# A change to a kernel

A Trainium2 kernel in raw Bass. Each change is traced through the code before it is run; then its result is given, and at the end why.

## The inputs

From the reference program:

~~~python
kernel_name = 'mk_pixart_resid_d1_seqx_r8_e7ac68'
~~~

The reference program's inputs, by name, type and shape:

~~~text
x: float32 [32, 128, 128]
ctx_1024: float32 [32, 128, 128]
condB_pt: float32 [32]
_lenS2: int32 [32]
L0_xcond_W_a: float32 [128, 128]
L0_xcond_W_c: float32 [128, 256]
L0_ffn_W_gate: float32 [128, 8]
L0_ffn_W_in: float32 [8, 128, 512]
L0_ffn_b_in: float32 [8, 512]
L0_ffn_W_out: float32 [8, 512, 128]
L0_ffn_b_out: float32 [8, 128]
~~~

## The kernel

This version passes the check below. Parts that the changes do not touch are left out, as marked.

~~~python
import numpy as np
import concourse.bass as bass
from concourse import mybir
from contextlib import ExitStack
F32 = mybir.dt.float32
BF16 = mybir.dt.bfloat16
I32 = mybir.dt.int32
U32 = mybir.dt.uint32
U8 = mybir.dt.uint8
ALU = mybir.AluOpType
ACT = mybir.ActivationFunctionType
AX = mybir.AxisListType.X
P = 128
NB = 32
GB = 4
NG = NB // GB
NH = 2
HB = NB // NH
HG = NG // NH
E = 8
K = 2
M = 512
MC = M // P
T = NB * K + E - 1
FIRST = -(-(HB * P * K - E * (P - 1)) // P)
T0 = HB * K + E
ROW = 132
TOKEN, SECOND = P, P + 1
NROWS = NB * P * K
SKIP = 65536.0
UN = 12
LT = 6
NX = 6
WPC = 4
FILLS = 3
AHEAD = 6
DB = 2
EPS = 1e-5
WINDOW = 16.0
DEV_POW = 128.0
def build(nc, x, ctx_in, pt, lens, w_a, w_c, w_gate, w_in, b_in, w_out, b_out, out):
    slots = nc.dram_tensor("slots", [T * P, ROW], F32, kind="Internal").ap()
    eout = nc.dram_tensor("eout", [NROWS, P], F32, kind="Internal").ap()
    mask_d = nc.dram_tensor("mask_d", [NB, P], U8, kind="Internal").ap()
    gauss_d = nc.dram_tensor("gauss_d", [NB, P], F32, kind="Internal").ap()
    with ExitStack() as es:
        def sb(name, shape, dt=F32):
            return es.enter_context(nc.sbuf_tensor(name, shape, dt))
        def sem(name):
            return es.enter_context(nc.semaphore(name))
        bank = [es.enter_context(nc.psum_tensor(f"bank{i}", [P, 512], F32)) for i in range(8)]
        p_encT = p_G = bank[0]
        p_xnT, p_V, p_log, p_S, p_alT, p_O, p_xmT = bank[1], bank[2], bank[3], bank[4], bank[5], bank[6], bank[7]
        p_rank, p_cnt = bank[3][:, P:P + HB * E], bank[3][:, P + HB * E:P + HB * E + E]
        p_binT = bank[7]
        p_H, p_xT, p_Y = [bank[0], bank[1]], [bank[7], bank[4]], [bank[6], bank[2]]
        ident = sb("ident", [P, P])
        tri = sb("tri", [P, P], BF16)
        ones_b = sb("ones_b", [P, P], BF16)
        neg = sb("neg", [P, 512])
        mhalf, epsc, mone = sb("mhalf", [P, GB]), sb("epsc", [P, GB]), sb("mone", [P, GB])
        zero = sb("zero", [P, 1])
        revidx = sb("revidx", [P, E])
        caps = sb("caps", [P, 16])
        ones8 = sb("ones8", [P, E])
        tilei = sb("tilei", [P, T])
        filler = sb("filler", [P, ROW])
        wa, wc = sb("wa", [P, P]), sb("wc", [P, 2 * P])
        waT, wcT = sb("waT", [P, P]), sb("wcT", [P, 2, P])
        wg = sb("wg", [P, E])
        wi, wo = sb("wi", [P, E * M]), sb("wo", [P, E * M])
        bin_r, binT = sb("bin_r", [E * MC, P]), sb("binT", [P, E * MC])
        boutb = sb("boutb", [P, E * P])
        ptc, lenc, lenf = sb("ptc", [NB, 1]), sb("lenc", [NB, 1], I32), sb("lenf", [NB, 1])
        idx = sb("idx", [NB, P])
        w_lo, w_hi = sb("w_lo", [NB, 1]), sb("w_hi", [NB, 1])
        below, dist, dist2 = sb("below", [NB, P]), sb("dist", [NB, P]), sb("dist2", [NB, P])
# ... lines 78 to 94 left out
        idle_v, idle_p, idle_a, idle_q = sb("idle_v", [1, 4]), sb("idle_p", [1, 1]), sb("idle_a", [1, 1]), sb("idle_q", [1, 1])
        r1, r2, r3 = (sb(n, [P, HB, E]) for n in ("r1", "r2", "r3"))
        oh1, oh2 = sb("oh1", [P, HB, E]), sb("oh2", [P, HB, E])
        cnt = sb("cnt", [P, HB, E], BF16)
        m1, m2, k1, k2 = (sb(n, [P, HB]) for n in ("m1", "m2", "k1", "k2"))
        md, me, mw = (sb(n, [P, HB]) for n in ("md", "me", "mw"))
        wt = sb("wt", [P, K, NB])
        nexp, cover = sb("nexp", [P, E]), sb("cover", [P, E, 16])
# ... lines 103 to 105 left out
        ends = sb("ends", [P, 3, E])
        pos, over = sb("pos", [P, HB, E]), sb("over", [P, HB, E])
        slotf, slot = sb("slotf", [P, K, HB]), sb("slot", [P, K, NB], U32)
        ecmp, eraw = sb("ecmp", [P, T - FIRST, 3 * E]), sb("eraw", [P, T])
        eidf, eidi = sb("eidf", [P, T]), sb("eidi", [P, T], I32)
# ... lines 111 to 117 left out
        part = xm
        yb = sb("yb", [P, HG, GB * K, P])
        s_par, s_wg, s_win, s_wst, s_wo = sem("s_par"), sem("s_wg"), sem("s_win"), sem("s_wst"), sem("s_wo")
        s_x = [sem(f"s_x{a}") for a in range(2)]
        s_enc = [sem(f"s_enc{a}") for a in range(2)]
        s_winb = [sem(f"s_winb{a}") for a in range(2)]
        s_wi, s_bin = sem("s_wi"), sem("s_bin")
        s_bias = sem("s_bias")
        s_fill = [sem(f"s_fill{h}") for h in range(NH)]
        s_scat = [sem(f"s_scat{h}") for h in range(NH)]
        s_xin = [sem(f"s_xin{a}") for a in range(UN)]
        s_yst = [sem(f"s_yst{a}") for a in range(UN)]
        s_yb = [sem(f"s_yb{a}") for a in range(HG)]
        s_y0 = sem("s_y0")
        s_out, s_out0 = sem("s_out"), sem("s_out0")
        s_cst, s_id, s_fil2 = sem("s_cst"), sem("s_id"), sem("s_fil2")
        s_w1, s_w2, s_w3, s_g = sem("s_w1"), sem("s_w2"), sem("s_w3"), sem("s_g")
        s_wT, s_wTc = sem("s_wT"), sem("s_wTc")
        s_bT, s_bTc = sem("s_bT"), sem("s_bTc")
        names = ("st1 mv1 ve1 rs1 mr1 nb1 xn st2 mv2 ve2 rs2 xm row Tenc encc Txn xnc G Gc V Vc S msk nmx exp rinv al "
                 "Tal alc O tanh x1 Txm xmc gate logc").split()
        q = {n: sem("q_" + n) for n in names}
        s_cnt, s_rank, s_rkc, s_slot = sem("s_cnt"), sem("s_rank"), sem("s_rkc"), sem("s_slot")
        s_r, s_ra, s_rp, s_route = sem("s_r"), sem("s_ra"), sem("s_rp"), sem("s_route")
        t_xT, t_xc, t_wi, t_up, t_pre, t_gelu = (sem("t_" + n) for n in "xT xc wi up pre gelu".split())
        t_down, t_y, t_dst = (sem("t_" + n) for n in "down y dst".split())
        s_idle, s_rows = sem("s_idle"), sem("s_rows")
        s_f1, s_ft, s_tfree, s_f2 = sem("s_f1"), sem("s_ft"), sem("s_tfree"), sem("s_f2")
        ov = out.rearrange("n q h -> q n h")
        block = es.enter_context(nc.Block())
        def wait(eng, s, value):
            if not (isinstance(value, int) and value <= 0):
                eng.wait_ge(s, value)
        def apart(eng, cell=0):
            if eng is nc.vector:
                nc.vector.memset(idle_v[:, cell:cell + 1], 0.0)
            else:
                nc.gpsimd.tensor_tensor(idle_p[:, :], mhalf[0:1, 0:1], mhalf[0:1, 0:1], ALU.add).then_inc(s_idle, 1)
        def live(k, r, d, n, u):
            v = r + d
            kk, rr = k + v // u, v % u
            return kk, rr, (not isinstance(kk, int)) or 0 <= kk * u + rr < n
        turns = (T - 2 * UN - 1) // UN
        def tile_loop(eng, step, late=None):
            for u in range(2 * UN - 1):
                step(u // UN, u % UN)
            last = turns if late else 1 + turns
            with eng.Fori(1, last) as k:
                for r in range(UN - 1, 2 * UN - 1):
                    step(k + r // UN, r % UN)
            for i, u in enumerate(range(UN - 1 + last * UN, T + 3)):
                step(u // UN, u % UN)
                if late and i < HG * LT:
                    late(i // LT, i % LT)
        @block.sync
        def _(sp):
            def load_x(k, a):
                g = 2 * k + a
                wait(sp, s_x[a], 16 * k)
                sp.dma_start(xs[:, bass.ds(GB * g, GB), :],
                             x[bass.ds(GB * g, GB)].rearrange("b q h -> q b h")).then_inc(s_x[a], 16)
            def load_ctx(k, a):
                g = 2 * k + a
                wait(sp, q["Tenc"], g - 1)
                sp.dma_start(enc[:, a], ctx_in[bass.ds(GB * g, GB)].rearrange("b l h -> l b h")).then_inc(s_enc[a], 16)
            def load_window(k, a):
                g = 2 * k + a
                wait(sp, q["al"], g - 1)
                sp.dma_start(mk[:, a].rearrange("p b l -> p (b l)"),
                             mask_d[bass.ds(GB * g, GB), :].rearrange("b l -> (b l)").partition_broadcast(P)
                             ).then_inc(s_winb[a], 16)
                sp.dma_start(gs[:, a].rearrange("p b l -> p (b l)"),
                             gauss_d[bass.ds(GB * g, GB), :].rearrange("b l -> (b l)").partition_broadcast(P)
                             ).then_inc(s_winb[a], 16)
            def copy_rows(k, a):
                g = 2 * k + a
                sp.wait_ge(q["xm"], g + 1)
                sp.dma_start(rows[:, bass.ds(GB * g, GB), 0:P], xm[:, a]).then_inc(s_rows, 16)
                sp.wait_ge(s_rows, 16 * (g + 1))
            load_x(0, 0)
            load_ctx(0, 0)
            sp.dma_start(wa[:, :], w_a).then_inc(s_par, 16)
            sp.dma_start(wc[:, :], w_c).then_inc(s_par, 16)
            sp.dma_start(ptc[:, :], pt.rearrange("(b o) -> b o", o=1)).then_inc(s_win, 16)
            sp.dma_start(lenc[:, :], lens.rearrange("(b o) -> b o", o=1)).then_inc(s_win, 16)
            load_x(0, 1)
            load_ctx(0, 1)
            sp.dma_start(wg[:, :], w_gate).then_inc(s_wg, 16)
            sp.dma_start(bin_r[:, :], b_in.rearrange("e (c m) -> (e c) m", m=P)).then_inc(s_bin, 16)
            sp.wait_ge(s_g, 2)
            sp.dma_start(mask_d, mask[:, :]).then_inc(s_wst, 16)
            sp.dma_start(gauss_d, gauss[:, :]).then_inc(s_wst, 16)
            sp.wait_ge(s_wst, 32)
            load_window(0, 0)
            load_x(1, 0)
# ... lines 213 to 218 left out
            def step(k, r):
                kk, a, ok = live(k, r, 2, NG, 2)
                if ok:
                    load_ctx(kk, a)
                kk, a, ok = live(k, r, 1, NG, 2)
                if ok:
                    load_window(kk, a)
                kk, a, ok = live(k, r, 3, NG, 2)
                if ok:
                    load_x(kk, a)
                kk, a, ok = live(k, r, -2, NG, 2)
                if ok:
                    copy_rows(kk, a)
            step(1, 0)
            with sp.Fori(1, 2) as k:
                step(k, 1)
                step(k + 1, 0)
            for st in range(5, NG + 2):
                step(st // 2, st % 2)
            def load_tile(k, a):
                t = UN * k + a
                wait(sp, t_xT, t - UN + 1)
                wait(sp, t_dst, t - UN + 1)
                sp.dma_start(xin[a][:, :], slots[bass.ds(t * P, P), :]).then_inc(s_xin[a], 16)
            sp.wait_ge(s_scat[0], 16 * K * HB)
            for t in range(FIRST):
                load_tile(t // UN, t % UN)
            sp.wait_ge(s_scat[1], 16 * K * HB)
            k0 = FIRST // UN + 1
            for t in range(FIRST, k0 * UN):
                load_tile(t // UN, t % UN)
            with sp.Fori(k0, T // UN) as k:
                for r in range(UN):
                    load_tile(k, r)
            ey = eout.rearrange("(p n) d -> p (n d)", p=P)
            ev = eout.rearrange("(p n) d -> p n d", p=P)
            yb0 = yb.rearrange("p a n d -> p (a n d)")
            def load_y0(g):
                wait(sp, s_y0, 16 * g)
                n = GB * K * P
                sp.dma_start(yb0[:, bass.ds(n * g, n)], ey[:, bass.ds(n * g, n)]).then_inc(s_y0, 16)
            for a in range(UN):
                sp.wait_ge(s_yst[a], 16 * len(range(a, T0, UN)))
            for i, t in enumerate(range(T // UN * UN, T)):
                if i % 3 == 0:
                    load_y0(i // 3)
                load_tile(t // UN, t % UN)
            for g0, g1 in ((0, HG - 2), (HG - 2, HG - 1)):
                sp.wait_ge(s_tfree, g1 + 1)
                sp.dma_start(ov[:, GB * g0:GB * g1, :], xs[:, GB * g0:GB * g1, :]).then_inc(s_out0, 16)
            sp.wait_ge(s_tfree, HG + 1)
            for a in range(UN):
                sp.wait_ge(s_yst[a], 16 * len(range(a, T, UN)))
            for g in range(HG, NG):
                sp.dma_start(yb[:, g - HG], ev[:, GB * K * g:GB * K * (g + 1), :]).then_inc(s_yb[g - HG], 16)
            sp.dma_start(ov[:, GB * (HG - 1):HB, :], xs[:, GB * (HG - 1):HB, :]).then_inc(s_out0, 16)
            for g in range(HG, NG):
                sp.wait_ge(s_f2, g - HG + 1)
                sp.wait_ge(s_tfree, g + 2)
                sp.dma_start(ov[:, GB * g:GB * (g + 1), :], xs[:, GB * g:GB * (g + 1), :]).then_inc(s_out, 16)
            sp.wait_ge(s_out0, 48)
            sp.wait_ge(s_out, 16 * HG)
        @block.gpsimd
        def _(pool):
# ... lines 283 to 306 left out
            def rstd(mv, ve, rs, a, s_mv, s_ve, s_rs, n):
                pool.wait_ge(s_mv, n)
                g.tensor_tensor(ve[:, a], mv[:, a, :, 1], epsc[:, :], ALU.add).then_inc(s_ve, 1)
                pool.wait_ge(s_ve, n)
                g.tensor_tensor(rs[:, a], ve[:, a], mhalf[:, :], ALU.pow).then_inc(s_rs, 1)
            def rstd1(kk, a):
                n = 2 * kk + a + 1
                rstd(mv1, ve1, rs1, a, q["mv1"], q["ve1"], q["rs1"], n)
                pool.wait_ge(q["rs1"], n)
                g.tensor_tensor(mr1[:, a], mv1[:, a, :, 0], rs1[:, a], ALU.mult).then_inc(q["mr1"], 1)
                pool.wait_ge(q["mr1"], n)
                g.tensor_tensor(nb1[:, a], mr1[:, a], mone[:, :], ALU.mult).then_inc(q["nb1"], 1)
            def step(k, r, first=None, then=None):
                kk, a, ok = live(k, r, 2, NG, 2)
                if ok:
                    rstd1(kk, a)
                if first:
                    first()
                kk, a, ok = live(k, r, -1, NG, 2)
                if ok:
                    rstd(mv2, ve2, rs2, a, q["mv2"], q["ve2"], q["rs2"], 2 * kk + a + 1)
                if then:
                    then()
            def scatter(h, n0, n1):
                for n in range(n0, n1):
                    for j in range(K):
                        g.indirect_dma_start(slots, bass.IndirectOffsetOnAxis(ap=slot[:, j, n:n + 1], axis=0),
                                             rows[:, n, :], None).then_inc(s_scat[h], 16)
            rstd1(0, 0)
            rstd1(0, 1)
            step(0, 0)
            step(0, 1)
            with pool.Fori(1, 3) as k:
                step(k, 0)
                step(k, 1)
            def first_rows():
                pool.wait_ge(s_fill[0], 16 * FILLS)
                pool.wait_ge(s_slot, 1)
                pool.wait_ge(s_rows, 16 * HG)
                scatter(0, 0, 2)
            step(3, 0, first_rows)
            step(3, 1, lambda: scatter(0, 2, 5))
            step(4, 0, lambda: scatter(0, 5, 8))
            scatter(0, 8, HB)
            pool.wait_ge(s_fill[1], 16 * FILLS)
            pool.wait_ge(s_slot, 2)
            pool.wait_ge(s_rows, 16 * NG)
            def store_y(k, r):
                kk, a, ok = live(k, r, -3, T, UN)
                if not ok:
                    return
                t = UN * kk + a
                pool.wait_ge(t_y, t + 1)
                pool.wait_ge(t_dst, t + 1)
                if not isinstance(t, int):
                    pool.wait_ge(s_idle, t - t0 + 1)
                    apart(nc.gpsimd)
                g.indirect_dma_start(eout, bass.IndirectOffsetOnAxis(ap=dst[a][:, :], axis=0), ys[a][:, :], None,
                                     bounds_check=NROWS - 1, oob_is_err=False).then_inc(s_yst[a], 16)
            t0 = 0
            for i in range(HB):
                scatter(1, HB + i, HB + i + 1)
                for _ in range(0 if i < AHEAD else 1 + (i % 3 > 0)):
                    store_y((t0 + 3) // UN, (t0 + 3) % UN)
                    t0 += 1
            while t0 % UN:
                store_y((t0 + 3) // UN, (t0 + 3) % UN)
                t0 += 1
            apart(nc.gpsimd)
            g.tensor_tensor(idle_q[:, :], mhalf[0:1, 0:1], mhalf[0:1, 0:1], ALU.add).then_inc(s_tfree, 1)
            def add_parts(gr, b0, i):
                pool.wait_ge(s_f1, GB * (gr + 1) - b0)
                pool.wait_ge(s_ft, gr + 1)
                xg = xs[:, bass.ds(GB * gr + b0, GB - b0), :]
                g.tensor_tensor(xg, xg, part[:, i, b0:GB, :], ALU.add).then_inc(s_tfree, 1)
            first = T // UN - 1
            with pool.Fori(t0 // UN, first) as k:
                for r in range(UN):
                    store_y(k + (r + 3) // UN, (r + 3) % UN)
            for t in range(UN * first, T):
                store_y((t + 3) // UN, (t + 3) % UN)
                gr, i = divmod(t - UN * first, LT)
                if gr < HG - 1 and i == 0:
                    add_parts(gr, 0, 0)
            add_parts(HG - 1, 0, 0)
            for gr in range(HG, NG):
                add_parts(gr, DB, gr % 2)
        @block.scalar
        def _(act):
            sc = nc.scalar
            def fill(h, i):
                lo, hi = (0, T0) if h == 0 else (T0, T)
                t0, t1 = lo + (hi - lo) * i // FILLS, lo + (hi - lo) * (i + 1) // FILLS
                act.dma_start(slots[t0 * P:t1 * P, :].rearrange("(p j) d -> p j d", p=P),
                              filler[:, :].unsqueeze(1).to_broadcast([P, t1 - t0, ROW])).then_inc(s_fill[h], 16)
            def load_wi(i):
                n = E // WPC
                act.dma_start(wi[:, bass.ds(i * n * M, n * M)].rearrange("p (e m) -> p e m", e=n),
                              w_in[bass.ds(i * n, n)].rearrange("e d m -> d e m")).then_inc(s_wi, 16)
            def load_wo(i):
                n = E // WPC
                act.dma_start(wo[:, i * n * M:(i + 1) * n * M].rearrange("p (ec d) -> p ec d", d=P),
                              w_out[i * n:(i + 1) * n].rearrange("e (c m) d -> m (e c) d", m=P)).then_inc(s_wo, 16)
            act.wait_ge(s_wT, 3)
            for c in range(3):
                sc.activation(waT[:, :] if c == 0 else wcT[:, c - 1, :], bank[1][:, c * P:(c + 1) * P],
                              ACT.Copy).then_inc(s_wTc, 1)
            act.wait_ge(s_w3, 1)
            sc.activation(gauss[:, :], dist2[:, :], ACT.Exp, scale=-1.0 / DEV_POW).then_inc(s_g, 1)
            def evac(dst_ap, src, s_in, s_done, n):
                act.wait_ge(s_in, n)
                sc.activation(dst_ap, src.rearrange("p (b c) -> p b c", b=GB), ACT.Copy).then_inc(s_done, 1)
            def norm1(kk, a, b0=0, b1=GB):
                g = 2 * kk + a
                if b0 == 0:
                    act.wait_ge(q["nb1"], g + 1)
                for b in range(b0, b1):
                    ins = sc.activation(xn[:, a, b, :], xs[:, bass.ds(GB * g + b, 1), :].squeeze(1), ACT.Identity,
                                        scale=rs1[:, a, b:b + 1], bias=nb1[:, a, b:b + 1])
                if b1 == GB:
                    ins.then_inc(q["xn"], 1)
            def step(k, r, tokens_last=False):
                k0, a0, ok0 = live(k, r, 0, NG, 2)
                k1, a1, ok1 = live(k, r, -1, NG, 2)
                k2, a2, ok2 = live(k, r, -2, NG, 2)
                kf, af, okf = live(k, r, 1, NG, 2)
                kn, an, okn = live(k, r, 2, NG, 2)
                g0, g1, g2, gf = 2 * k0 + a0, 2 * k1 + a1, 2 * k2 + a2, 2 * kf + af
                if ok1:
                    evac(alT[:, :, :], p_alT[:, :], q["Tal"], q["alc"], g1 + 1)
                if okf:
                    evac(encT[:, :, :], p_encT[:, :], q["Tenc"], q["encc"], gf + 1)
                if ok0:
                    act.wait_ge(q["nmx"], g0 + 1)
                    for b in range(GB):
                        ins = sc.activation(ex[:, b, :], p_S[:, b * P:(b + 1) * P], ACT.Exp, bias=nmax[:, a0, b:b + 1],
                                            accum_out=ssum[:, a0, b:b + 1])
                    ins.then_inc(q["exp"], 1)
                if ok1:
                    act.wait_ge(q["O"], g1 + 1)
                    sc.activation(p_O[:, :], p_O[:, :], ACT.Tanh).then_inc(q["tanh"], 1)
                if okf:
                    evac(xnT[:, af], p_xnT[:, :], q["Txn"], q["xnc"], gf + 1)
                if ok2 and not tokens_last:
                    evac(xmT[:, :, :], p_xmT[:, :], q["Txm"], q["xmc"], g2 + 1)
                if okf:
                    evac(Gs[:, :, :], p_G[:, :], q["G"], q["Gc"], gf + 1)
                if okn:
                    norm1(kn, an, 0, 1)
                if okf:
                    evac(Vs[:, af], p_V[:, :], q["V"], q["Vc"], gf + 1)
                if ok2 and tokens_last:
                    evac(xmT[:, :, :], p_xmT[:, :], q["Txm"], q["xmc"], g2 + 1)
                if okn:
                    norm1(kn, an, 1, 2)
                if ok2:
                    act.wait_ge(q["gate"], g2 + 1)
                    sc.activation(logits[:, bass.ds(GB * g2, GB), :],
                                  p_log[:, 0:GB * E].rearrange("p (b e) -> p b e", b=GB), ACT.Copy).then_inc(q["logc"], 1)
                if okn:
                    norm1(kn, an, 2, GB)
            def gate_exp(h):
                act.wait_ge(s_ra, h + 1)
                sc.activation(me[:, :], md[:, :], ACT.Exp).then_inc(s_rp, 1)
            evac(encT[:, :, :], p_encT[:, :], q["Tenc"], q["encc"], 1)
# ... lines 472 to 476 left out
            step(0, 0)
            act.wait_ge(s_bT, 1)
            sc.activation(binT[:, :], p_binT[:, 0:E * MC], ACT.Copy).then_inc(s_bTc, 1)
            step(0, 1)
            act.wait_ge(s_fil2, 2)
            fill(0, 0)
            fill(0, 1)
            with act.Fori(1, 3) as k:
                step(k, 0)
                load_wi(2 * k - 2)
                step(k, 1)
                load_wi(2 * k - 1)
            fill(0, 2)
            load_wo(0)
            step(3, 0, tokens_last=True)
            gate_exp(0)
            for i in range(FILLS):
                fill(1, i)
            load_wo(1)
            step(3, 1)
            load_wo(2)
            load_wo(3)
            step(4, 0)
            act.dma_start(boutb[:, :], b_out.rearrange("e m -> (e m)").partition_broadcast(P)).then_inc(s_bias, 16)
            step(4, 1)
            gate_exp(1)
            act.wait_ge(s_rp, 2)
            sc.activation(idle_a[:, :], me[0:1, 0:1], ACT.Gelu)
            def copy_x(t, a):
                act.wait_ge(t_xT, t + 1)
                sc.activation(xT[a % 2][:, :], p_xT[a % 2][:, 0:P], ACT.Copy).then_inc(t_xc, 1)
            def tile_step(k, r):
                kk, a, ok = live(k, r, 2, T, UN)
                if ok:
                    copy_x(UN * kk + a, a)
                kk, a, ok = live(k, r, 0, T, UN)
                if ok:
                    t = UN * kk + a
                    act.wait_ge(t_pre, t + 1)
                    wait(act, t_down, t - 2)
                    sc.activation(hid[a % 3][:, :, :], pre[a % 2][:, :, :], ACT.Gelu).then_inc(t_gelu, 1)
            def scale_y(g, b, y, i):
                n = GB * g + b
                w = wt[:, 1, n:n + 1] if isinstance(n, int) else wt[:, 1, bass.ds(n, 1)]
                return sc.activation(part[:, i, b, :], y, ACT.Copy, scale=w)
            def late(g, i):
                if i == 0:
                    act.wait_ge(s_y0, 16 * (g + 1))
                    act.wait_ge(s_tfree, g + 1)
                if i < GB:
                    ins = scale_y(g, i, yb[:, :, K * i + 1, :][:, g, :], 0)
                    if i == GB - 1:
                        ins.then_inc(s_ft, 1)
            copy_x(0, 0)
            copy_x(1, 1)
            tile_loop(act, tile_step, late)
            for g in range(HG, NG):
                act.wait_ge(s_yb[g - HG], 16)
                act.wait_ge(s_tfree, max(g, HG + 1))
                for b in range(DB, GB):
                    ins = scale_y(g, b, yb[:, g - HG, K * b + 1, :], g % 2)
                ins.then_inc(s_ft, 1)
        @block.vector
        def _(dve):
            v = nc.vector
            def window():
                dve.wait_ge(s_win, 32)
                dve.wait_ge(s_cst, 1)
                v.tensor_copy(lenf[:, :], lenc[:, :]).then_inc(s_w1, 1)
                v.tensor_scalar(w_lo[:, :], ptc[:, :], -WINDOW, 0.0, ALU.add, ALU.max).then_inc(s_w1, 1)
                v.tensor_scalar(dist[:, :], idx[:, :], ptc[:, :], None, ALU.subtract).then_inc(s_w1, 1)
                dve.wait_ge(s_w1, 3)
                v.tensor_scalar(w_hi[:, :], ptc[:, :], WINDOW, lenf[:, :], ALU.add, ALU.min).then_inc(s_w2, 1)
                v.tensor_tensor(dist2[:, :], dist[:, :], dist[:, :], ALU.mult).then_inc(s_w3, 1)
                v.tensor_scalar(below[:, :], idx[:, :], w_lo[:, :], None, ALU.is_lt).then_inc(s_w2, 1)
                dve.wait_ge(s_w2, 2)
                v.tensor_scalar(above[:, :], idx[:, :], w_hi[:, :], None, ALU.is_gt).then_inc(s_w2, 1)
                dve.wait_ge(s_w2, 3)
                v.tensor_tensor(mask[:, :], above[:, :], below[:, :], ALU.max).then_inc(s_g, 1)
            def stats(src, st, mv, a, s_st, s_mv, n):
                for b in range(GB):
                    ins = v.bn_stats(st[:, a, b, :], src(b))
                ins.then_inc(s_st, 1)
                dve.wait_ge(s_st, n)
                apart(nc.vector, 2 if st is st1 else 3)
                for b in range(GB):
                    ins = v.bn_aggr(mv[:, a, b, :], st[:, a, b, :])
                ins.then_inc(s_mv, 1)
            def normalise(dstf, src, mv, rs, a, s_rs, s_done, n):
                dve.wait_ge(s_rs, n)
                for b in range(GB):
                    ins = v.tensor_scalar(dstf(b), src(b), mv[:, a, b, 0:1], rs[:, a, b:b + 1], ALU.subtract, ALU.mult)
                ins.then_inc(s_done, 1)
            def xsrc(g):
                return lambda b: xs[:, bass.ds(GB * g + b, 1), :].squeeze(1) if not isinstance(g, int) else xs[:, GB * g + b, :]
            def stats1(kk, a):
                g = 2 * kk + a
                dve.wait_ge(s_x[a], 16 * (kk + 1))
                stats(xsrc(g), st1, mv1, a, q["st1"], q["mv1"], g + 1)
            def step(k, r, more=lambda i: None):
                k0, a0, ok0 = live(k, r, 0, NG, 2)
                k1, a1, ok1 = live(k, r, -1, NG, 2)
                k2, a2, ok2 = live(k, r, -2, NG, 2)
                kf, af, okf = live(k, r, 1, NG, 2)
                kn, an, okn = live(k, r, 2, NG, 2)
                g0, g1, g2, gf = 2 * k0 + a0, 2 * k1 + a1, 2 * k2 + a2, 2 * kf + af
                if ok0:
                    dve.wait_ge(q["S"], g0 + 1)
                    dve.wait_ge(s_winb[a0], 32 * (k0 + 1))
                    apart(nc.vector, 1)
                    sv = p_S[:, :].rearrange("p (b l) -> p b l", b=GB)
                    v.copy_predicated(sv, mk[:, a0], neg[:, :].rearrange("p (b l) -> p b l", b=GB)).then_inc(q["msk"], 1)
                    more(0)
                    dve.wait_ge(q["msk"], g0 + 1)
                    v.tensor_reduce(nmax[:, a0, :], sv, AX, ALU.max, negate=True).then_inc(q["nmx"], 1)
                more(1)
                if ok2:
                    if isinstance(g2, int):
                        wait(dve, s_rows, 16 * (g2 - 1))
                    normalise(lambda b: xm[:, a2, b, :], xsrc(g2), mv2, rs2, a2, q["rs2"], q["xm"], g2 + 1)
                if okn:
                    stats1(kn, an)
                more(2)
                if ok0:
                    dve.wait_ge(q["exp"], g0 + 1)
                    v.reciprocal(rinv[:, a0, :], ssum[:, a0, :]).then_inc(q["rinv"], 1)
                    more(3)
                    wait(dve, q["Tal"], g0)
                    dve.wait_ge(q["rinv"], g0 + 1)
                    for b in range(GB):
                        ins = v.scalar_tensor_tensor(al[:, b, :], ex[:, b, :], rinv[:, a0, b:b + 1], gs[:, a0, b, :],
                                                     ALU.mult, ALU.mult)
                    ins.then_inc(q["al"], 1)
                more(4)
                if ok1:
                    dve.wait_ge(q["tanh"], g1 + 1)
                    v.tensor_tensor(xs[:, bass.ds(GB * g1, GB), :], p_O[:, :].rearrange("p (b h) -> p b h", b=GB),
                                    xs[:, bass.ds(GB * g1, GB), :], ALU.add).then_inc(q["x1"], 1)
                    more(5)
                    dve.wait_ge(q["x1"], g1 + 1)
                    apart(nc.vector, 0)
                    stats(xsrc(g1), st2, mv2, a1, q["st2"], q["mv2"], g1 + 1)
                more(6)
# ... lines 620 to 623 left out
            step(0, 1)
            with dve.Fori(1, 3) as k:
                step(k, 0)
                step(k, 1)
            links = [0]
            def link(ins):
                links[0] += 1
                ins.then_inc(s_r, 1)
                dve.wait_ge(s_r, links[0])
            def linked():
                if links[0]:
                    dve.wait_ge(s_r, links[0])
                links[0] += 1
            def wide(ap):
                return ap.unsqueeze(2).to_broadcast([P, HB, E])
            def route(h, i):
                n = slice(HB * h, HB * (h + 1))
                lg = logits[:, n, :]
                rev = revidx[:, :].unsqueeze(1).to_broadcast([P, HB, E])
                src, m, kx, oh = (lg, m1, k1, oh1) if i < 6 else (r3[:, :, :], m2, k2, oh2)
                if i == 0:
                    dve.wait_ge(q["logc"], HG * (h + 1))
                    dve.wait_ge(s_cst, 13)
                linked()
                if i in (0, 6):
                    v.tensor_reduce(m[:, :], src, AX, ALU.max).then_inc(s_r, 1)
                elif i in (1, 7):
                    v.tensor_tensor(r1[:, :, :], src, wide(m[:, :]), ALU.is_equal).then_inc(s_r, 1)
                elif i in (2, 8):
                    v.tensor_tensor(r2[:, :, :], r1[:, :, :], rev, ALU.mult).then_inc(s_r, 1)
                elif i in (3, 9):
                    v.tensor_reduce(kx[:, :], r2[:, :, :], AX, ALU.max).then_inc(s_r, 1)
                elif i in (4, 10):
                    v.tensor_tensor(oh[:, :, :], r2[:, :, :], wide(kx[:, :]), ALU.is_equal).then_inc(s_r, 1)
# ... lines 658 to 664 left out
            def over_experts(ap):
                return ap[:, :].unsqueeze(1).to_broadcast([P, HB, E])
            def place(h):
                n = slice(HB * h, HB * (h + 1))
                dve.wait_ge(s_rank, h + 1)
                count, rank = p_cnt, p_rank.rearrange("p (n e) -> p n e", e=E)
                cum = ends[:, 0, :] if h == 0 else cumx[:, :]
                if h == 0:
                    link(v.tensor_scalar(nexp[:, :], count, -float(P - 1), None, ALU.add))
                else:
                    link(v.scalar_tensor_tensor(nexp[:, :], count, -float(P), left[:, :], ALU.add, ALU.add))
                link(v.tensor_tensor(cover[:, :, :], nexp[:, :].unsqueeze(2).to_broadcast([P, E, 16]),
# ... lines 677 to 679 left out
                if h == 0:
# ... lines 681 to 686 left out
                    link(v.tensor_tensor(gap[:, :], carry[:, :], cum, ALU.subtract))
                else:
                    v.tensor_scalar(lim[:, :], left[:, :], -1.0, float(P), ALU.mult, ALU.add)
                    v.scalar_tensor_tensor(start[:, :], carry[:, :], float(P), left[:, :], ALU.mult, ALU.add)
# ... lines 691 to 703 left out
            def tile_experts(h):
                n = slice(HB * h, HB * (h + 1))
                tt, kinds = (slice(0, FIRST), 1) if h == 0 else (slice(FIRST, T), 3)
                nt = tt.stop - tt.start
                cmp = ecmp[:, 0:nt, 0:kinds * E]
# ... lines 709 to 720 left out
            for i in range(12):
                route(0, i)
            step(3, 0, lambda i: place(0) if i == 1 else None)
            step(3, 1)
            step(4, 0, lambda i: tile_experts(0) if i == 4 else None)
            step(4, 1)
            for i in range(12):
                route(1, i)
            place(1)
            tile_experts(1)
            def load_expert(kk, a):
                dve.reg_load(expert[a % NX], eidi[0:1, bass.ds(UN * kk + a, 1)])
            def copy_wi(a):
                ev = dve.snap(expert[a % NX], min_val=0, max_val=E - 1)
                v.tensor_copy(wi_t[a % 3][:, :], wi[:, bass.ds(ev * M, M)]).then_inc(t_wi, 1)
            def tile_step(k, r):
                kk, a, ok = live(k, r, -3, T, UN)
                if ok:
                    t = UN * kk + a
                    ev = dve.snap(expert[a % NX], min_val=0, max_val=E - 1)
                    dve.wait_ge(t_down, t + 1)
                    v.tensor_tensor(ys[a][:, :], p_Y[a % 2][:, 0:P], boutb[:, bass.ds(ev * P, P)], ALU.add).then_inc(t_y, 1)
                kk, a, ok = live(k, r, 0, T, UN)
                if ok:
                    t = UN * kk + a
                    ev = dve.snap(expert[a % NX], min_val=0, max_val=E - 1)
                    dve.wait_ge(t_up, t + 1)
                    wait(dve, t_gelu, t - 1)
                    v.tensor_tensor(pre[a % 2][:, :, :], p_H[a % 2][:, :].rearrange("p (c t) -> p c t", c=MC),
                                    binT[:, bass.ds(ev * MC, MC)].unsqueeze(2).to_broadcast([P, MC, P]), ALU.add
                                    ).then_inc(t_pre, 1)
                kk, a, ok = live(k, r, 2, T, UN)
                if ok:
                    load_expert(kk, a)
                    copy_wi(a)
                kk, a, ok = live(k, r, 0, T, UN)
                if ok:
                    t = UN * kk + a
                    wait(dve, s_yst[a], 16 * kk)
                    v.tensor_scalar(dst[a][:, :], xin[a][:, SECOND:SECOND + 1], eidf[:, bass.ds(t, 1)],
                                    xin[a][:, TOKEN:TOKEN + 1], ALU.is_equal, ALU.add).then_inc(t_dst, 1)
            def add_y(g, j, b, ybuf):
                n = GB * g + b
                xa = xs[:, n, :] if isinstance(n, int) else xs[:, bass.ds(n, 1), :].squeeze(1)
                w = wt[:, j, n:n + 1] if isinstance(n, int) else wt[:, j, bass.ds(n, 1)]
                return v.scalar_tensor_tensor(xa, ybuf, w, xa, ALU.mult, ALU.add)
            def late(g, i):
                if i == 0:
                    dve.wait_ge(s_y0, 16 * (g + 1))
                if i < GB:
                    add_y(g, 0, i, yb[:, :, K * i, :][:, g, :]).then_inc(s_f1, 1)
            dve.wait_ge(s_bias, 16)
            dve.wait_ge(s_bTc, 1)
            expert = [dve.alloc_register(f"expert{a}") for a in range(NX)]
            dve.wait_ge(s_wi, 16 * WPC)
            for a in range(2):
                load_expert(0, a)
                copy_wi(a)
            tile_loop(dve, tile_step, late)
            for g in range(HG, NG):
                dve.wait_ge(s_yb[g - HG], 16)
                for b in [*range(DB, GB), *range(DB)]:
                    add_y(g, 0, b, yb[:, g - HG, K * b, :]).then_inc(s_f1, 1)
                for b in range(DB):
                    dve.wait_ge(s_f1, GB * (g + 1) - DB + b + 1)
                    ins = add_y(g, 1, b, yb[:, g - HG, K * b + 1, :])
                ins.then_inc(s_f2, 1)
        @block.tensor
        def _(pe):
            mm, tr = nc.tensor.matmul, nc.tensor.transpose
            def warm_up(n):
                for _ in range(n):
                    tr(bank[3][:, 0:P], ident[:, :], ident[:, :])
            pe.wait_ge(s_id, 4)
            warm_up(14)
            pe.wait_ge(s_par, 32)
            for c in range(3):
                tr(bank[1][:, c * P:(c + 1) * P], wa[:, :] if c == 0 else wc[:, (c - 1) * P:c * P],
                   ident[:, :]).then_inc(s_wT, 1)
            pe.wait_ge(s_wTc, 3)
            pe.wait_ge(s_bin, 16)
            tr(p_binT[:, 0:E * MC], bin_r[:, :], ident[0:E * MC, 0:E * MC]).then_inc(s_bT, 1)
            def transpose4(dst_p, src, s):
                for b in range(GB):
                    ins = tr(dst_p[:, b * P:(b + 1) * P], src[:, b, :], ident[:, :])
                ins.then_inc(s, 1)
            def context(kk, a):
                pe.wait_ge(s_enc[a], 16 * (kk + 1))
                transpose4(p_encT, enc[:, a], q["Tenc"])
            def tokens(kk, a):
                pe.wait_ge(q["xn"], 2 * kk + a + 1)
                transpose4(p_xnT, xn[:, a], q["Txn"])
            def key_product(kk, a):
                g = 2 * kk + a
                pe.wait_ge(q["encc"], g + 1)
                mm(p_G[:, :], waT[:, :], encT[:, :, :].rearrange("p b l -> p (b l)"), start=True, stop=True).then_inc(q["G"], 1)
            def value_product(kk, a):
                g = 2 * kk + a
                wait(pe, q["Vc"], g)
                for b in range(GB):
                    ins = mm(p_V[:, b * P:(b + 1) * P], encT[:, b, :], wcT[:, 0, :], start=True, stop=True)
                ins.then_inc(q["V"], 1)
            def products(kk, a):
                key_product(kk, a)
                value_product(kk, a)
            def step(k, r, ranks_of=None):
                k0, a0, ok0 = live(k, r, 0, NG, 2)
                k1, a1, ok1 = live(k, r, -1, NG, 2)
                k2, a2, ok2 = live(k, r, -2, NG, 2)
                kf, af, okf = live(k, r, 1, NG, 2)
                g0, g1, g2, gf = 2 * k0 + a0, 2 * k1 + a1, 2 * k2 + a2, 2 * kf + af
                if ok0:
                    pe.wait_ge(q["xnc"], g0 + 1)
                    pe.wait_ge(q["Gc"], g0 + 1)
                    wait(pe, q["exp"], g0)
                    for b in range(GB):
                        ins = mm(p_S[:, b * P:(b + 1) * P], xnT[:, a0, b, :], Gs[:, b, :], start=True, stop=True)
                    ins.then_inc(q["S"], 1)
                if ok0 and isinstance(g0, int) and g0 == 0:
                    value_product(k0, a0)
                if ok1:
                    pe.wait_ge(q["al"], g1 + 1)
                    transpose4(p_alT, al, q["Tal"])
                if okf:
                    context(kf, af)
                if ranks_of is not None:
                    rank(ranks_of)
                if ok1:
                    pe.wait_ge(q["alc"], g1 + 1)
                    pe.wait_ge(q["Vc"], g1 + 1)
                    wait(pe, q["x1"], g1)
                    for b in range(GB):
                        o = p_O[:, b * P:(b + 1) * P]
                        mm(o, xnT[:, a1, b, :], wcT[:, 1, :], start=True, stop=False)
                        ins = mm(o, alT[:, b, :], Vs[:, a1, b, :], start=False, stop=True)
                    ins.then_inc(q["O"], 1)
                if okf:
                    tokens(kf, af)
                if okf and ranks_of is not None:
                    products(kf, af)
                if ok2:
                    pe.wait_ge(q["xm"], g2 + 1)
                    transpose4(p_xmT, xm[:, a2], q["Txm"])
                if okf and ranks_of is None:
                    products(kf, af)
                if ok2:
                    pe.wait_ge(q["xmc"], g2 + 1)
                    if ranks_of is not None:
                        pe.wait_ge(s_rkc, ranks_of + 1)
                    for b in range(GB):
                        ins = mm(p_log[:, b * E:(b + 1) * E], xmT[:, b, :], wg[:, :], start=True, stop=True)
                    ins.then_inc(q["gate"], 1)
            def rank(h):
                pe.wait_ge(s_cnt, h + 1)
                pe.wait_ge(q["logc"], HG * (h + 1))
                rk = p_rank.rearrange("p (n e) -> p n e", e=E)
                mm(rk, tri[:, :], cnt[:, :, :], start=True, stop=False)
                for n in range(1, HB):
                    mm(rk[:, n:HB, :], ones_b[:, :], cnt[:, 0:HB - n, :], start=False, stop=n == HB - 1)
                for n in range(HB):
                    ins = mm(p_cnt, ones_b[:, :], cnt[:, n, :], start=n == 0, stop=n == HB - 1)
                ins.then_inc(s_rank, 1)
            context(0, 0)
# ... lines 884 to 888 left out
            pe.wait_ge(s_bTc, 1)
            with pe.Fori(1, 3) as k:
                step(k, 0)
                step(k, 1)
# ... lines 893 to 899 left out
            def x_transpose(t, kk, a):
                pe.wait_ge(s_xin[a], 16 * (kk + 1))
                wait(pe, t_xc, t - 1)
                tr(p_xT[a % 2][:, 0:P], xin[a][:, 0:P], ident[:, :]).then_inc(t_xT, 1)
            expert = [pe.alloc_register(f"expert{a}") for a in range(NX)]
            def tile_step(k, r):
                kk, a, ok = live(k, r, 0, T, UN)
                if ok:
                    t = UN * kk + a
                    pe.wait_ge(t_xc, t + 1)
                    pe.wait_ge(t_wi, t + 1)
                    wait(pe, t_pre, t - 1)
                    for c in range(MC):
                        ins = mm(p_H[a % 2][:, c * P:(c + 1) * P], wi_t[a % 3][:, c * P:(c + 1) * P], xT[a % 2][:, :],
# ... lines 914 to 922 left out
                if ok:
                    t = UN * kk + a
                    ev = pe.snap(expert[a % NX], min_val=0, max_val=E - 1)
                    pe.wait_ge(t_gelu, t + 1)
                    wait(pe, t_y, t - 1)
                    for c in range(MC):
                        ins = mm(p_Y[a % 2][:, 0:P], hid[a % 3][:, c, :], wo[:, bass.ds(ev * M + c * P, P)],
# ... lines 930 to 942 left out
def kernel(x, ctx_1024, condB_pt, _lenS2, L0_xcond_W_a, L0_xcond_W_c, L0_ffn_W_gate, L0_ffn_W_in, L0_ffn_b_in,
           L0_ffn_W_out, L0_ffn_b_out):
    import numpy as _np
    import concourse.bacc as _bacc
    from concourse import mybir as _mybir
    from concourse.bass_utils import run_bass_kernel_spmd as _run
    ins = dict(x=x, ctx=ctx_1024, pt=condB_pt, lens=_lenS2, w_a=L0_xcond_W_a, w_c=L0_xcond_W_c, w_gate=L0_ffn_W_gate,
               w_in=L0_ffn_W_in, b_in=L0_ffn_b_in, w_out=L0_ffn_W_out, b_out=L0_ffn_b_out)
    nc = _bacc.Bacc("TRN2", target_bir_lowering=False, num_devices=1)
    arrays, args = {}, []
    for name, a in ins.items():
        a = _np.ascontiguousarray(a)
        arrays[f"in_{name}"] = a
        args.append(nc.dram_tensor(f"in_{name}", a.shape, _mybir.dt.from_np(a.dtype), kind="ExternalInput").ap())
    o = nc.dram_tensor("out", (NB, P, P), F32, kind="ExternalOutput").ap()
# ... lines 958 to 961 left out
~~~

## The check

Each version is built for the chip and then run in the instruction-level simulator with its race detector on. The run must end, and the outputs must be finite and agree with the reference within bounds. A version can fail by a data race, a semaphore race, a deadlock, NaN or inf, wrong values, a read of memory that it has not written, or a refusal by the build. The simulator fills memory that was never written with NaN and refuses most reads of bytes that still belong to an earlier tile.

## Change 1, to the kernel above

~~~diff
--- before.py
+++ after.py
@@ -29,11 +29,10 @@
 NROWS = NB * P * K
 SKIP = 65536.0
 UN = 12
-LT = 6
 NX = 6
 WPC = 4
 FILLS = 3
-AHEAD = 6
+AHEAD = 12
 DB = 2
 EPS = 1e-5
 WINDOW = 16.0
@@ -161,14 +160,17 @@
         def tile_loop(eng, step, late=None):
             for u in range(2 * UN - 1):
                 step(u // UN, u % UN)
-            last = turns if late else 1 + turns
-            with eng.Fori(1, last) as k:
+            with eng.Fori(1, 1 + turns) as k:
                 for r in range(UN - 1, 2 * UN - 1):
                     step(k + r // UN, r % UN)
-            for i, u in enumerate(range(UN - 1 + last * UN, T + 3)):
+            first = (1 + turns) * UN + UN - 1
+            for u in range(first, T + 3):
                 step(u // UN, u % UN)
-                if late and i < HG * LT:
-                    late(i // LT, i % LT)
+                if late:
+                    late(*divmod(u - first, GB))
+            if late:
+                for i in range(T + 3 - first, HB):
+                    late(*divmod(i, GB))
         @block.sync
         def _(sp):
             def load_x(k, a):
@@ -366,7 +368,7 @@
             t0 = 0
             for i in range(HB):
                 scatter(1, HB + i, HB + i + 1)
-                for _ in range(0 if i < AHEAD else 1 + (i % 3 > 0)):
+                for _ in range(0 if i < AHEAD else 2):
                     store_y((t0 + 3) // UN, (t0 + 3) % UN)
                     t0 += 1
             while t0 % UN:
@@ -379,16 +381,16 @@
                 pool.wait_ge(s_ft, gr + 1)
                 xg = xs[:, bass.ds(GB * gr + b0, GB - b0), :]
                 g.tensor_tensor(xg, xg, part[:, i, b0:GB, :], ALU.add).then_inc(s_tfree, 1)
-            first = T // UN - 1
+            first = T // UN
             with pool.Fori(t0 // UN, first) as k:
                 for r in range(UN):
                     store_y(k + (r + 3) // UN, (r + 3) % UN)
             for t in range(UN * first, T):
                 store_y((t + 3) // UN, (t + 3) % UN)
-                gr, i = divmod(t - UN * first, LT)
-                if gr < HG - 1 and i == 0:
-                    add_parts(gr, 0, 0)
-            add_parts(HG - 1, 0, 0)
+                gr, b = divmod(t - UN * first, GB)
+                if b == 0:
+                    add_parts(gr, 0, gr % 2)
+            add_parts(HG - 1, 0, (HG - 1) % 2)
             for gr in range(HG, NG):
                 add_parts(gr, DB, gr % 2)
         @block.scalar
@@ -519,20 +521,19 @@
                 n = GB * g + b
                 w = wt[:, 1, n:n + 1] if isinstance(n, int) else wt[:, 1, bass.ds(n, 1)]
                 return sc.activation(part[:, i, b, :], y, ACT.Copy, scale=w)
-            def late(g, i):
-                if i == 0:
+            def late(g, b):
+                if b == 0:
                     act.wait_ge(s_y0, 16 * (g + 1))
-                    act.wait_ge(s_tfree, g + 1)
-                if i < GB:
-                    ins = scale_y(g, i, yb[:, :, K * i + 1, :][:, g, :], 0)
-                    if i == GB - 1:
-                        ins.then_inc(s_ft, 1)
+                    wait(act, s_tfree, g)
+                ins = scale_y(g, b, yb[:, g, K * b + 1, :], g % 2)
+                if b == GB - 1:
+                    ins.then_inc(s_ft, 1)
             copy_x(0, 0)
             copy_x(1, 1)
             tile_loop(act, tile_step, late)
             for g in range(HG, NG):
                 act.wait_ge(s_yb[g - HG], 16)
-                act.wait_ge(s_tfree, max(g, HG + 1))
+                act.wait_ge(s_tfree, g)
                 for b in range(DB, GB):
                     ins = scale_y(g, b, yb[:, g - HG, K * b + 1, :], g % 2)
                 ins.then_inc(s_ft, 1)
@@ -764,11 +765,10 @@
                 xa = xs[:, n, :] if isinstance(n, int) else xs[:, bass.ds(n, 1), :].squeeze(1)
                 w = wt[:, j, n:n + 1] if isinstance(n, int) else wt[:, j, bass.ds(n, 1)]
                 return v.scalar_tensor_tensor(xa, ybuf, w, xa, ALU.mult, ALU.add)
-            def late(g, i):
-                if i == 0:
+            def late(g, b):
+                if b == 0:
                     dve.wait_ge(s_y0, 16 * (g + 1))
-                if i < GB:
-                    add_y(g, 0, i, yb[:, :, K * i, :][:, g, :]).then_inc(s_f1, 1)
+                add_y(g, 0, b, yb[:, g, K * b, :]).then_inc(s_f1, 1)
             dve.wait_ge(s_bias, 16)
             dve.wait_ge(s_bTc, 1)
             expert = [dve.alloc_register(f"expert{a}") for a in range(NX)]
~~~

### Trace

**Step 1. Hunks in order.**
- Constants: `LT` is removed and `AHEAD` goes from 6 to 12. `AHEAD` sets where Pool mixes stores into its second scatter.
- `tile_loop`: the device loop is now `Fori(1, 1 + turns)` for all callers. `late` is called as `late(*divmod(u - first, GB))`, with a leftover loop. This affects ACT and DVE.
- Pool scatter loop: two stores per trip from `i = 12`. This moves `t0`, `s_idle` and `s_yst`.
- Pool tail: `first = T // UN`, and `add_parts` uses `part` half `gr % 2`. This touches `s_f1`, `s_ft`, `s_tfree`, `xs` and `part`.
- ACT `late` and ACT tail: waits on `s_tfree` drop to `g`, writes go to `part[:, g % 2]`.
- DVE `late`: the `i < GB` guard goes and the indexing of `yb` is rewritten.

**Step 2. Numbers.** T = 64 + 7 = 71. FIRST = ceil(3080/128) = 25. T0 = 40. `turns = (71 - 24 - 1)//12 = 3`. HG = 4, HB = 16.

**Step 3. Does `tile_loop` still visit every step once?** The prologue gives u = 0..22. The loop k = 1, 2, 3 gives 23..34, 35..46, 47..58. `first = 4*12 + 11 = 59`, and the static tail is u = 59..73. Inside the loop `live` returns true for any register `kk`, so the range must be safe unaided: the largest look-ahead is 58 + 2 = 60 < 71, and the smallest look-back is 23 - 3 = 20. Each step occurs once. The modulo indices survive the register form because 12 is divisible by 2, 3 and 6.

**Step 4. `late` coverage.** At u = 59..73, `u - first` is 0..14, giving (0,0) to (3,2). `range(T + 3 - first, HB)` is `range(15, 16)`, giving (3,3). All sixteen pairs occur once, as integers. `yb[:, g, K * b, :]` names the same bytes as `yb[:, :, K * i, :][:, g, :]`.

**Step 5. Pool stores.** `i` = 12..15 issues two stores each, t = 0..7, and `while t0 % UN` adds 8..11, so t0 = 12. `Fori(1, 5)` with `store_y(k + (r + 3) // UN, (r + 3) % UN)` gives t = 12k + r, so 12..59. The static tail is 60..70. Every tile is stored once.

The loop waits `s_idle` at `t - t0 + 1`. At t = 12 the value is 1, met by the single `apart` before the loop. That store's own `apart` makes 2, which t = 13 waits for. At t = 59 the value is 48, after 48 aparts. The count matches. (Lines 283 to 306 are left out, but the form does not depend on which t0 is used.)

**Step 6. Can the later stores starve tiles?** Pool now issues twelve scatter trips before store 0. Tiles 0..24 are loaded after `s_scat[0]` alone, so they advance without the second scatter. DVE stops at tile 12 on `wait(dve, s_yst[a], 16 * kk)`, i.e. `s_yst[0] >= 16`. The stores of 0..7 need `t_y >= 8`, written at u = 10, before that stop. The stores of 8..11 need `ys` of tile 11 at u = 14, which asks for stores 0, 1 and 2, already issued. No cycle appears here.

**Step 7. Pool tail against DVE and ACT.** `divmod(t - 60, 4)` has remainder 0 at t = 60, 64, 68, giving `add_parts` 0, 1, 2; group 3 follows the loop.
- `add_parts(0)` blocks Pool after store 60 until `s_f1 >= 4`, raised at u = 62. DVE's `dst` at u = 62 needs store 50, issued earlier. SP must load up to tile 64 for ACT's `copy_x` at u = 62. That load waits `t_dst >= 53` and follows `load_y0(1)`, which only needs `s_y0 >= 16`.
- `add_parts(1)` blocks until u = 66. That needs store 54 and load 68, which waits `t_dst >= 57`. ACT's (1,0) asks `s_tfree >= 1`.
- `add_parts(2)` blocks until u = 70. That needs store 58, and ACT's (2,0) asks `s_tfree >= 2`, which is group 0 added.
- ACT's (3,0) at u = 71 asks 3, which is group 1 added; the final add follows (3,3).

Is `s_y0` early enough? Group 1's load precedes load 63, group 2's load 66, group 3's load 69. The matching waits come after u = 63, 67 and 71, so SP never depends on a blocked step. `load_y0(0)` needs stores 0..39, all in the Pool loop. No cycle.

**Step 8. Is `part` still protected as a double buffer?** `s_tfree` is 1 after `idle_q`, and 2 + gr after group gr is added. ACT for group g reuses the half of group g - 2, whose add brings the count to g. The wait is exactly `g`: g = 2 waits 2, g = 3 waits 3, tail g = 4 waits 4 (group 2), g = 5 waits 5 (group 3), g = 6 waits 6, g = 7 waits 7. `add_parts(HG - 1, 0, (HG - 1) % 2)` reads half 1, where ACT wrote group 3, and the tail pairs on `gr % 2` too. In the other direction `s_ft >= gr + 1` is raised by the last of ACT's four writes. The Trainium skill's PSUM page calls the ScalarE queue strict FIFO.

**Step 9. Group 0 no longer waits for `s_tfree`.** `part = xm`, and the old wait of 1 followed Pool's `s_rows` at `16 * NG`, so it proved that the row copies had read `xm`. With g = 0, `wait(act, s_tfree, g)` emits nothing. Can ACT overwrite `xm[:, 0]` while `copy_rows(3, 0)` still reads it? ACT has just waited `s_y0 >= 16`. SP issued that DMA after executing `sp.wait_ge(s_rows, 16 * (g + 1))` for all eight groups, which is a wait on full completion, not issue order. Only the first `load_y0` can supply those 16, as the second waits for them. The skill's DMA page says the full increment means the data has landed. PE's reads of `xm` are covered by ACT's `q["Txm"]` waits in `evac`, and DVE's writes precede those transposes through `q["xm"]`. The suspicion fails.

**Step 10. `yb` reuse and output.** SP refills `yb` after `s_tfree >= 5`. That means group 3 was added, which needed `s_f1 >= 16` and `s_ft >= 4`, so both engines' reads of `yb` are over. The early output of groups 0 and 1 waits 3, group 2 waits 4, group 3 comes after 5. Each matches 2 + gr. Tail stores wait `g + 2` and `s_f2`, also consistent.

**Step 11. `xs` and neighbours.** DVE adds group g + 1 while Pool adds group g, in disjoint slices; for groups 0 to 3 Pool waits for DVE's four increments first. In `late` each `xs` slice is touched by DVE once, so there is no back-to-back dependence. Operands are SBUF for Pool, shapes [P, 4, 128] on both sides for groups 0 to 3. No PSUM access moves. The printed code has no remaining use of `LT`.

**Step 12. Weighing.** No fault was found in counts, ordering or progress. The riskiest access is ACT's unguarded first write to `part[:, 0]`, closed by SP's `sp.wait_ge(s_rows, 16 * (g + 1))` before the `s_y0` load. The double buffer is closed by `wait(act, s_tfree, g)`. Parts of `tile_step` and the end of the PE block are left out, but the changed lines do not rely on a new property there. The forecast is that the version passes.

Verdict before the run: it passes the check (chance of passing: 90 in 100).

### Result

The version passed the check.

## Why change 1 passed

A near version deadlocked:

~~~text
DeadlockException: Deadlock detected!
simulate(): machine quiescent with 7 timeline(s) still parked — deadlock:
  Core 0: ACT waits for PL, PL waits for DVE, DVE waits for PE, PE waits for ACT.
  The program has branches, so an instruction said to be still to come may never run.
  Core 0: ACT is stuck at I-1657 (Activation, kernel.py:522): s_tfree (Sem217) is 1 and must be >= 2. PL I-1025 (TensorTensor, kernel.py:383) would add 1, but comes 4 instructions after I-1019, where PL is stuck; 6 more instructions would add to it.
[cut]
~~~

From that version to this one:

~~~diff
--- before.py
+++ after.py
@@ -388,7 +388,8 @@
             for t in range(UN * first, T):
                 store_y((t + 3) // UN, (t + 3) % UN)
-                if t > UN * first and t % GB == 0 and (t - UN * first) // GB <= HG - 1:
-                    add_parts((t - UN * first) // GB - 1, 0, 0)
-            add_parts(HG - 1, 0, 0)
+                gr, b = divmod(t - UN * first, GB)
+                if b == 0:
+                    add_parts(gr, 0, gr % 2)
+            add_parts(HG - 1, 0, (HG - 1) % 2)
             for gr in range(HG, NG):
                 add_parts(gr, DB, gr % 2)
@@ -521,12 +522,11 @@
                 w = wt[:, 1, n:n + 1] if isinstance(n, int) else wt[:, 1, bass.ds(n, 1)]
                 return sc.activation(part[:, i, b, :], y, ACT.Copy, scale=w)
-            def late(g, i):
-                if i == 0:
+            def late(g, b):
+                if b == 0:
                     act.wait_ge(s_y0, 16 * (g + 1))
-                    act.wait_ge(s_tfree, g + 1)
-                if i < GB:
-                    ins = scale_y(g, i, yb[:, :, K * i + 1, :][:, g, :], 0)
-                    if i == GB - 1:
-                        ins.then_inc(s_ft, 1)
+                    wait(act, s_tfree, g)
+                ins = scale_y(g, b, yb[:, g, K * b + 1, :], g % 2)
+                if b == GB - 1:
+                    ins.then_inc(s_ft, 1)
             copy_x(0, 0)
             copy_x(1, 1)
@@ -534,5 +534,5 @@
             for g in range(HG, NG):
                 act.wait_ge(s_yb[g - HG], 16)
-                act.wait_ge(s_tfree, max(g, HG + 1))
+                act.wait_ge(s_tfree, g)
                 for b in range(DB, GB):
                     ins = scale_y(g, b, yb[:, g - HG, K * b + 1, :], g % 2)
@@ -766,9 +766,8 @@
                 w = wt[:, j, n:n + 1] if isinstance(n, int) else wt[:, j, bass.ds(n, 1)]
                 return v.scalar_tensor_tensor(xa, ybuf, w, xa, ALU.mult, ALU.add)
-            def late(g, i):
-                if i == 0:
+            def late(g, b):
+                if b == 0:
                     dve.wait_ge(s_y0, 16 * (g + 1))
-                if i < GB:
-                    add_y(g, 0, i, yb[:, :, K * i, :][:, g, :]).then_inc(s_f1, 1)
+                add_y(g, 0, b, yb[:, g, K * b, :]).then_inc(s_f1, 1)
             dve.wait_ge(s_bias, 16)
             dve.wait_ge(s_bTc, 1)
~~~

It holds because ACT's wait on Pool never needs a store that ACT itself holds back. Pool calls `add_parts(gr, 0, gr % 2)` at t = 60, 64, 68, after that tile's store. Store 60 waits `t_y >= 61`, raised by DVE at u = 63, and needs Gelu 60, which ACT issues at u = 60. ACT first asks for group 0's add at (2,0), u = 67, through `wait(act, s_tfree, g)`. The halves `g % 2` make that wait enough.

In the near version group 0's add came at t = 64, after store 64, and `act.wait_ge(s_tfree, g + 1)` asked for 2 already at (1,0), u = 63. The message shows this: `s_tfree` is 1 (`idle_q` only) and must be 2. Pool, likely in store 64's wait, needs tile 64's `ys`, which needs PE's down product and Gelu 64; ACT issues that at u = 64, behind its wait. The rule comes from the code and the message: each engine runs its stream in order.

By the code, either the earlier add or the weaker wait alone would break this cycle (not run). The near version also never adds group 2, since t = 72 is outside the range; "6 more instructions" after I-1025 fits seven adds, not eight.

On a chip. No chip run of this version is shown, and a pass in the simulator leaves that open.

The trace in hindsight. Step 7 decided it, with step 8 for the halves, but step 7 left out the link that the near version broke: `add_parts` sits behind a store's `t_y` wait.

Step 7: "blocks Pool after store 60 until `s_f1 >= 4`, raised at u = 62": store 60 already needs `t_y >= 61` from u = 63, so `s_f1` is 4 by then. The same holds for groups 1 and 2.

Step 6: "twelve scatter trips before store 0": thirteen, since trip i = 12 scatters first. "asks for stores 0, 1 and 2": `ys` of tile 11 comes before u = 14's `dst`, so only 0 and 1.

Step 7: "all in the Pool loop": stores 0..11 are issued before that loop, so only 12..39 of them are in it. Step 8: "ACT's four writes" holds for groups 0 to 3; in the tail ACT writes two, b = 2 and 3. Neither slip changes the outcome.

The pass settles, for the checker, the dropped `s_tfree` wait of group 0 (step 9). Step 5 set left-out lines aside.

To carry over. When adds on one engine are interleaved with a pipeline's last stores and another engine waits for them, follow the store in front of each add back to the waiting engine's own issue order, and count that every group is added once.
